# A change to a kernel

A Trainium2 kernel in raw Bass. Each change is traced through the code before it is run; then its result is given, and at the end why.

## The inputs

From the reference program:

~~~python
kernel_name = 'mk_xattn_ffn_d1_seqx_r8_7afb2b'
~~~

The reference program's inputs, by name, type and shape:

~~~text
x: float32 [4, 512, 128]
ctx_1024: float32 [4, 77, 128]
L0_xattn_Wq: float32 [128, 128]
L0_xattn_bq: float32 [128]
L0_xattn_Wk: float32 [128, 128]
L0_xattn_bk: float32 [128]
L0_xattn_Wv: float32 [128, 128]
L0_xattn_bv: float32 [128]
L0_ffn_w1: float32 [8, 512, 128]
L0_ffn_w2: float32 [8, 128, 256]
L0_ffn_router_w: float32 [8, 128]
~~~

## The kernel

This version passes the check below.

~~~python
import concourse.bass as bass
from concourse import mybir
from contextlib import ExitStack
def xattn_moe_kernel(
    nc: bass.Bass,
    x_rows: bass.AP,
    x_cols: bass.AP,
    key_pack: bass.AP,
    proj_pack: bass.AP,
    bv_row: bass.AP,
    w1_cols: bass.AP,
    w2_cols: bass.AP,
    out: bass.AP,
):
    fp32 = mybir.dt.float32
    fp32r = mybir.dt.float32r
    ALU = mybir.AluOpType
    ACT = mybir.ActivationFunctionType
    AX = mybir.AxisListType
    P = 128
    D = 128
    E = w2_cols.shape[1] // (2 * D)
    T = 512
    B = x_cols.shape[1] // T
    J = T // P
    KEYS = (key_pack.shape[1] - D - 2) // B
    S = 2 * E
    EPS = 1e-5
    FAR = 1e30
    BANKS = 2
    SIL = 4
    NY = 16
    NS = 4
    SPLIT_LAG = 10
    OUT_LAG = 12
    CPART = 4
    EP = E // CPART
    ctx = ExitStack()
    with ctx:
        def sb(name, shape, dt=fp32):
            return ctx.enter_context(nc.sbuf_tensor(name, shape, dt))
        def sem(name):
            return ctx.enter_context(nc.semaphore(name))
        x = sb("x", [P, B * J, D])
        xT = sb("xT", [D, B, T])
        kpack = sb("kpack", [D, B * KEYS + D + 2])
        ppack = sb("ppack", [D, 2 * D + E])
        bv = sb("bv", [KEYS, D])
        ctxT = kpack[:, 0:B * KEYS]
        wkT = kpack[:, B * KEYS:B * KEYS + D]
        bk = kpack[:, B * KEYS + D:B * KEYS + D + 1]
        bq = kpack[:, B * KEYS + D + 1:B * KEYS + D + 2]
        wq = ppack[:, 0:D]
        wvT = ppack[:, D:2 * D]
        wrT = ppack[:, 2 * D:2 * D + E]
        ident = sb("ident", [P, P])
        ones = sb("ones", [P, P])
        half_neg = sb("half_neg", [P, J])
        order = sb("order", [P, J, E])
        act_warm = sb("act_warm", [P, 1])
        wq_mean = sb("wq_mean", [D, 1])
        wq_scaled = sb("wq_scaled", [D, D])
        wq_c = sb("wq_c", [D, D])
        bq_rep = sb("bq_rep", [D, P])
        kT = sb("kT", [D, B * KEYS])
        mT = sb("mT", [D, B * KEYS])
        cbias = sb("cbias", [P, B * KEYS])
        v = sb("v", [KEYS, B, D])
        st = sb("st", [P, B * J, 6])
        mv = sb("mv", [P, B * J, 2])
        veps = sb("veps", [P, B * J])
        rstd = sb("rstd", [P, B * J])
        attn = sb("attn", [P, B * J, KEYS])
        nmax = sb("nmax", [P, B * J])
        esum = sb("esum", [P, B * J])
        rsum = sb("rsum", [P, B * J])
        eT = sb("eT", [KEYS, T])
        x2 = sb("x2", [P, J, D])
        st2 = sb("st2", [P, J, 6])
        mv2 = sb("mv2", [P, J, 2])
        veps2 = sb("veps2", [P, J])
        rstd2 = sb("rstd2", [P, J])
        xn2 = sb("xn2", [P, J, D])
        x2T = sb("x2T", [D, B, T])
        xh = sb("xh", [D, 2, T], fp32r)
        xl = sb("xl", [D, 2, T], fp32r)
        wr = sb("wr", [D, 2, E], fp32r)
        w1_hi = sb("w1_hi", [D, E, 4 * P], fp32r)
        w1_lo = sb("w1_lo", [D, E, 4 * P], fp32r)
        w2_hi = sb("w2_hi", [P, E, 2 * D], fp32r)
        w2_lo = sb("w2_lo", [P, E, 2 * D], fp32r)
        w2_raw = sb("w2_raw", [P, E, 2 * D])
        gates = sb("gates", [P, E, T])
        w1_raw = gates[:]
        top = sb("top", [P, J])
        top2 = sb("top2", [P, J])
        first1 = sb("first1", [P, J])
        first2 = sb("first2", [P, J])
        logits = sb("logits", [P, J, E])
        dist = sb("dist", [P, J, E])
        rest = sb("rest", [P, J, E])
        rest0 = sb("rest0", [P, J, E])
        mark1 = sb("mark1", [P, J, E])
        mark2 = sb("mark2", [P, J, E])
        pick1 = sb("pick1", [P, J, E])
        pick2 = sb("pick2", [P, J, E])
        picks = sb("picks", [P, J, E])
        tanh_h = sb("tanh_h", [P, J, E])
        den = sb("den", [P, J, E])
        rden = sb("rden", [P, J, E])
        prob = sb("prob", [P, J, E])
        psum_e = sb("psum_e", [P, J])
        rpsum = sb("rpsum", [P, J])
        probn = sb("probn", [P, J, E])
        comb = sb("comb", [P, E, J])
        combT = sb("combT", [E * J, P])
        silu = sb("silu", [P, SIL, T])
        y = sb("y", [P, NY, T])
        y_hi = sb("y_hi", [P, NS, T], fp32r)
        y_lo = sb("y_lo", [P, NS, T], fp32r)
        out_sb = sb("out_sb", [D, 2, T])
        comb_dram = nc.dram_tensor("comb_scratch", (B, E * J, P), fp32).ap()
        bank = [ctx.enter_context(nc.psum_tensor(f"bank{i}", [P, T], fp32)) for i in range(8)]
        gate_ps = bank[0:2]
        up_ps = bank[2:4]
        out_ps = bank[4]
        bank_e, bank_o, bank_r = bank[5], bank[6], bank[7]
        kT_ps, v_ps, m_ps, cb_ps = bank[0], bank[1], bank[2], bank[3]
        scores_ps = [bank_e, out_ps, bank[1], bank[3]]
        def parts(b):
            return [range(0, J // 2), range(J // 2, J)] if b == 0 else [range(J)]
        def attn_bank(b, j):
            return bank_r if b == 0 and j >= J // 2 else bank_e
        def value_bank(b, j):
            return bank[1] if b == 0 and j >= J // 2 else bank_o
        s_kpack, s_ppack, s_bv = sem("s_kpack"), sem("s_ppack"), sem("s_bv")
        s_rows = [sem(f"s_rows{b}") for b in range(B)]
        s_cols = [sem(f"s_cols{b}") for b in range(B)]
        s_w1 = [sem(f"s_w1_{e}") for e in range(E)]
        s_w2 = [sem(f"s_w2_{e}") for e in range(2)]
        s_ident0, s_ident, s_ones, s_half, s_order = (
            sem("s_ident0"), sem("s_ident"), sem("s_ones"), sem("s_half"), sem("s_order"))
        s_wqmean, s_wqc, s_bqrep = sem("s_wqmean"), sem("s_wqc"), sem("s_bqrep")
        s_kT_ps, s_kT = sem("s_kT_ps"), sem("s_kT")
        s_v_ps, s_v = sem("s_v_ps"), sem("s_v")
        s_m_ps, s_mT = sem("s_m_ps"), sem("s_mT")
        s_cb_ps, s_cbias = sem("s_cb_ps"), sem("s_cbias")
        s_wrhi, s_wrlo = sem("s_wrhi"), sem("s_wrlo")
        s_w1hi, s_w1lo, s_w2hi, s_w2lo = sem("s_w1hi"), sem("s_w1lo"), sem("s_w2hi"), sem("s_w2lo")
        s_st, s_mv, s_veps, s_rstd = sem("s_st"), sem("s_mv"), sem("s_veps"), sem("s_rstd")
        s_score_ps, s_score, s_nmax, s_exp, s_rsum = (
            sem("s_score_ps"), sem("s_score"), sem("s_nmax"), sem("s_exp"), sem("s_rsum"))
        s_eT_ps, s_eT, s_av = sem("s_eT_ps"), sem("s_eT"), sem("s_av")
        s_x2, s_st2, s_mv2, s_veps2, s_rstd2, s_xn2 = (
            sem("s_x2"), sem("s_st2"), sem("s_mv2"), sem("s_veps2"), sem("s_rstd2"), sem("s_xn2"))
        s_x2T_ps, s_x2T, s_xnT_ps, s_xh, s_xl = (
            sem("s_x2T_ps"), sem("s_x2T"), sem("s_xnT_ps"), sem("s_xh"), sem("s_xl"))
        s_logit_ps, s_logits, s_top, s_dist, s_tanh = sem("s_logit_ps"), sem("s_logits"), sem("s_top"), sem("s_dist"), sem("s_tanh")
        s_mark1, s_first1, s_pick1, s_rest0, s_top2, s_rest, s_mark2, s_first2, s_pick2, s_picks = (
            sem("s_mark1"), sem("s_first1"), sem("s_pick1"), sem("s_rest0"), sem("s_top2"), sem("s_rest"),
            sem("s_mark2"), sem("s_first2"), sem("s_pick2"), sem("s_picks"))
        s_den, s_rden, s_prob, s_psum, s_rpsum, s_probn = (
            sem("s_den"), sem("s_rden"), sem("s_prob"), sem("s_psum"), sem("s_rpsum"), sem("s_probn"))
        s_comb, s_combT_ps, s_combT, s_comb_out = (
            sem("s_comb"), sem("s_combT_ps"), sem("s_combT"), sem("s_comb_out"))
        s_gates = [sem(f"s_gates{c}") for c in range(CPART)]
        s_gate, s_up, s_silu, s_y, s_yc, s_yh, s_yl, s_down = (
            sem("s_gate"), sem("s_up"), sem("s_silu"), sem("s_y"), sem("s_yc"), sem("s_yh"), sem("s_yl"),
            sem("s_down"))
        s_final, s_out = sem("s_final"), sem("s_out")
        block = ctx.enter_context(nc.Block())
        KEY_PARTS = [(0, KEYS), (KEYS, B * KEYS)]
        def bcast(ap, n):
            return ap.unsqueeze(2).to_broadcast([P, J, n])
        @block.sync
        def _(sp):
            sp.dma_start(kpack[:], key_pack).then_inc(s_kpack, 16)
            sp.dma_start(xT[:, 0, :], x_cols[:, 0:T]).then_inc(s_cols[0], 16)
            sp.dma_start(bv[:], bv_row.to_broadcast([KEYS, D])).then_inc(s_bv, 16)
            def load_w1(e):
                sp.dma_start(w1_raw[:, e, :], w1_cols[:, e * 4 * P:(e + 1) * 4 * P]).then_inc(s_w1[e], 16)
            def load_w2(part):
                half = E // 2
                sp.dma_start(w2_raw[:, part * half:(part + 1) * half, :],
                             w2_cols[:, part * half * 2 * D:(part + 1) * half * 2 * D]).then_inc(s_w2[part], 16)
            def store(b):
                sp.wait_ge(s_final, b + 1)
                sp.dma_start(out[:, b * T:(b + 1) * T], out_sb[:, b % 2, :]).then_inc(s_out, 16)
            def load_rows(b):
                sp.dma_start(x[:, b * J:(b + 1) * J, :],
                             x_rows[:, b * J * D:(b + 1) * J * D]).then_inc(s_rows[b], 16)
            def load_cols(b):
                sp.dma_start(xT[:, b, :], x_cols[:, b * T:(b + 1) * T]).then_inc(s_cols[b], 16)
            load_rows(1)
            load_w1(0)
            load_rows(2)
            load_rows(3)
            load_cols(1)
            load_w1(1)
            load_cols(2)
            load_cols(3)
            load_w2(0)
            for e in range(2, E):
                load_w1(e)
            load_w2(1)
            for b in range(B):
                sp.wait_ge(s_combT, b + 1)
                sp.dma_start(comb_dram[b, :, :], combT[:]).then_inc(s_comb_out, 16)
                sp.wait_ge(s_comb_out, 16 * (b + 1))
                if b >= 1:
                    sp.wait_ge(s_yc, S * b)
                else:
                    sp.wait_ge(s_w1lo, E)
                for c in range(CPART):
                    src = comb_dram[b, c * EP * J:(c + 1) * EP * J, :].rearrange("r p -> (r p)")
                    sp.dma_start(gates[:, c * EP:(c + 1) * EP, :].rearrange("p e t -> p (e t)"),
                                 src.unsqueeze(0).to_broadcast([P, EP * T])).then_inc(s_gates[c], 16)
                if b >= 1:
                    store(b - 1)
            store(B - 1)
            sp.wait_ge(s_out, 16 * B)
        @block.gpsimd
        def _(pool):
            nc.gpsimd.memset(ident[:], 0.0).then_inc(s_ident0, 1)
            nc.gpsimd.memset(half_neg[:], -0.5).then_inc(s_half, 1)
            pool.wait_ge(s_ident0, 1)
            nc.gpsimd.affine_select(out=ident[:], in_=ident[:], compare_op=ALU.not_equal, fill=1.0, base=0,
                                    pattern=[[-1, P]], channel_multiplier=1).then_inc(s_ident, 1)
            pool.wait_ge(s_half, 1)
            def inverse_std(variance, v_eps, r_std, s_mid, n_mid, s_done, n_done):
                nc.gpsimd.tensor_scalar(v_eps, variance, EPS, None, ALU.add).then_inc(s_mid, n_done)
                pool.wait_ge(s_mid, n_mid)
                nc.gpsimd.tensor_tensor(r_std, v_eps, half_neg[:, 0:n_done], ALU.pow).then_inc(s_done, n_done)
            def first_norm(b):
                r = slice(b * J, (b + 1) * J)
                pool.wait_ge(s_mv, J * (b + 1))
                inverse_std(mv[:, r, 1], veps[:, r], rstd[:, r], s_veps, J * (b + 1), s_rstd, J)
            def second_norm(b):
                if b >= 1:
                    pool.wait_ge(s_xn2, J * b)
                for part in parts(b):
                    r, done = slice(part.start, part.stop), J * b + part.stop
                    pool.wait_ge(s_mv2, done)
                    inverse_std(mv2[:, r, 1], veps2[:, r], rstd2[:, r], s_veps2, done, s_rstd2, len(part))
            def split_w1(e):
                pool.wait_ge(s_w1[e], 16)
                pool.wait_ge(s_w1hi, e + 1)
                nc.gpsimd.tensor_tensor(w1_lo[:, e, :], w1_raw[:, e, :], w1_hi[:, e, :].bitcast(fp32),
                                        ALU.subtract).then_inc(s_w1lo, 1)
            def split_w2(e):
                pool.wait_ge(s_w2[e // (E // 2)], 16)
                pool.wait_ge(s_w2hi, e + 1)
                nc.gpsimd.tensor_tensor(w2_lo[:, e, :], w2_raw[:, e, :], w2_hi[:, e, :].bitcast(fp32),
                                        ALU.subtract).then_inc(s_w2lo, 1)
            first_norm(0)
            first_norm(1)
            first_norm(2)
            first_norm(3)
            split_w1(0)
            second_norm(0)
            for e in range(1, E):
                split_w1(e)
                split_w2(e - 1)
            split_w2(E - 1)
            for b in range(B):
                if b + 1 < B:
                    second_norm(b + 1)
                for s in range(S):
                    g = S * b + s
                    if s % (S // CPART) == 0:
                        pool.wait_ge(s_gates[s // (S // CPART)], 16 * (b + 1))
                    pool.wait_ge(s_y, g + 1)
                    nc.gpsimd.tensor_tensor(y[:, g % NY, :], y[:, g % NY, :], gates[:, s // 2, :],
                                            ALU.mult).then_inc(s_yc, 1)
        @block.scalar
        def _(act):
            act.dma_start(ppack[:], proj_pack).then_inc(s_ppack, 16)
            act.dma_start(x[:, 0:J, :], x_rows[:, 0:J * D]).then_inc(s_rows[0], 16)
            act.wait_ge(s_ones, 1)
            nc.scalar.activation(act_warm[:], ones[:, 0:1], ACT.Exp)
            def move_k(i):
                a, z = KEY_PARTS[i]
                act.wait_ge(s_kT_ps, i + 1)
                nc.scalar.activation(kT[:, a:z], kT_ps[:, a:z], ACT.Identity, bias=bk).then_inc(s_kT, 1)
            def move_keys(i):
                a, z = KEY_PARTS[i]
                act.wait_ge(s_m_ps, i + 1)
                nc.scalar.activation(mT[:, a:z], m_ps[:, a:z], ACT.Copy).then_inc(s_mT, 1)
                act.wait_ge(s_cb_ps, i + 1)
                nc.scalar.activation(cbias[:, a:z], cb_ps[:, a:z], ACT.Copy).then_inc(s_cbias, 1)
            def softmax_exp(b):
                for j in range(b * J, (b + 1) * J):
                    act.wait_ge(s_nmax, j + 1)
                    nc.scalar.activation(attn[:, j, :], attn[:, j, :], ACT.Exp, bias=nmax[:, j:j + 1],
                                         accum_out=esum[:, j:j + 1]).then_inc(s_exp, 1)
            def weights_hi(e):
                act.wait_ge(s_w1[e], 16)
                nc.scalar.activation(w1_hi[:, e, :], w1_raw[:, e, :], ACT.Copy).then_inc(s_w1hi, 1)
                act.wait_ge(s_w2[e // (E // 2)], 16)
                nc.scalar.activation(w2_hi[:, e, :], w2_raw[:, e, :], ACT.Copy).then_inc(s_w2hi, 1)
            def move_eT(b):
                if b >= 1:
                    act.wait_ge(s_av, J * b)
                for part in parts(b):
                    t = slice(part.start * P, part.stop * P)
                    act.wait_ge(s_eT_ps, J * b + part.stop)
                    nc.scalar.activation(eT[:, t], attn_bank(b, part.start)[0:KEYS, t],
                                         ACT.Copy).then_inc(s_eT, len(part))
            def move_x2T(b):
                act.wait_ge(s_x2T_ps, b + 1)
                nc.scalar.activation(x2T[:, b, :], bank_o[:], ACT.Copy).then_inc(s_x2T, 1)
            def round_x(b):
                for part in parts(b):
                    t = slice(part.start * P, part.stop * P)
                    act.wait_ge(s_xnT_ps, J * b + part.stop)
                    nc.scalar.activation(xh[:, b % 2, t], attn_bank(b, part.start)[:, t],
                                         ACT.Copy).then_inc(s_xh, len(part))
            def router_tanh(b):
                act.wait_ge(s_dist, b + 1)
                if b >= 1:
                    act.wait_ge(s_prob, b)
                nc.scalar.activation(tanh_h[:], dist[:], ACT.Tanh, scale=0.5).then_inc(s_tanh, 1)
            def move_combT(b):
                act.wait_ge(s_combT_ps, b + 1)
                if b >= 1:
                    act.wait_ge(s_comb_out, 16 * b)
                nc.scalar.activation(combT[:], bank_r[0:E * J, 0:P], ACT.Copy).then_inc(s_combT, 1)
            def silu_step(g):
                act.wait_ge(s_gate, g + 1)
                if g >= SIL:
                    act.wait_ge(s_y, g - SIL + 1)
                nc.scalar.activation(silu[:, g % SIL, :], gate_ps[g % 2][:], ACT.Silu).then_inc(s_silu, 1)
            def round_y(g):
                act.wait_ge(s_yc, g + 1)
                if g >= NS:
                    act.wait_ge(s_down, g - NS + 1)
                nc.scalar.activation(y_hi[:, g % NS, :], y[:, g % NY, :], ACT.Copy).then_inc(s_yh, 1)
            move_k(0)
            move_keys(0)
            move_k(1)
            softmax_exp(0)
            move_eT(0)
            weights_hi(0)
            move_keys(1)
            move_x2T(0)
            weights_hi(1)
            round_x(0)
            for b in range(1, B):
                softmax_exp(b)
            router_tanh(0)
            for b in range(B):
                for s in range(S):
                    g = S * b + s
                    silu_step(g)
                    if b == 0 and s < E - 2:
                        weights_hi(s + 2)
                    if g >= SPLIT_LAG:
                        round_y(g - SPLIT_LAG)
                    if s == 4:
                        move_combT(b)
                    if b + 1 < B:
                        if s == 1:
                            move_eT(b + 1)
                        if s == 6:
                            move_x2T(b + 1)
                        if s == 9:
                            round_x(b + 1)
                        if s == 12:
                            router_tanh(b + 1)
            for g in range(S * B - SPLIT_LAG, S * B):
                round_y(g)
        @block.vector
        def _(dve):
            nc.vector.memset(ones[:], 1.0).then_inc(s_ones, 1)
            for e in range(E):
                last = nc.vector.memset(order[:, :, e], float(E - e))
            last.then_inc(s_order, 1)
            def first_stats(b):
                dve.wait_ge(s_rows[b], 16)
                for j in range(b * J, (b + 1) * J):
                    nc.vector.bn_stats(st[:, j, :], x[:, j, :]).then_inc(s_st, 1)
                for j in range(b * J, (b + 1) * J):
                    dve.wait_ge(s_st, j + 1)
                    nc.vector.bn_aggr(mv[:, j, :], st[:, j, :]).then_inc(s_mv, 1)
            def centre_wq():
                dve.wait_ge(s_ppack, 16)
                nc.vector.tensor_scalar(wq_scaled[:], wq, 1.0 / D, None, ALU.mult, ALU.add,
                                        accum_out=wq_mean[:]).then_inc(s_wqmean, 1)
                dve.wait_ge(s_kpack, 16)
                dve.wait_ge(s_ones, 1)
                nc.vector.tensor_scalar(bq_rep[:], ones[:], bq, None, ALU.mult).then_inc(s_bqrep, 1)
                dve.wait_ge(s_wqmean, 1)
                nc.vector.tensor_scalar(wq_c[:], wq, wq_mean[:], None, ALU.subtract).then_inc(s_wqc, 1)
            def split_router():
                nc.vector.tensor_copy(wr[:, 0, :], wrT).then_inc(s_wrhi, 1)
                dve.wait_ge(s_wrhi, 1)
                nc.vector.tensor_tensor(wr[:, 1, :], wrT, wr[:, 0, :].bitcast(fp32), ALU.subtract).then_inc(s_wrlo, 1)
            def move_v():
                dve.wait_ge(s_v_ps, 1)
                dve.wait_ge(s_bv, 16)
                nc.vector.tensor_tensor(v[:], v_ps[0:KEYS, :].rearrange("k (b d) -> k b d", d=D),
                                        bv[:].unsqueeze(1).to_broadcast([KEYS, B, D]), ALU.add).then_inc(s_v, 1)
            def scale_scores(b):
                dve.wait_ge(s_score_ps, b + 1)
                dve.wait_ge(s_rstd, J * (b + 1))
                dve.wait_ge(s_cbias, 1 if b == 0 else 2)
                for j in range(J):
                    n = b * J + j
                    nc.vector.scalar_tensor_tensor(
                        out=attn[:, n, :], in0=scores_ps[b][:, j * KEYS:(j + 1) * KEYS], scalar=rstd[:, n:n + 1],
                        in1=cbias[:, b * KEYS:(b + 1) * KEYS], op0=ALU.mult, op1=ALU.add).then_inc(s_score, 1)
                for part in parts(b):
                    r = slice(b * J + part.start, b * J + part.stop)
                    dve.wait_ge(s_score, r.stop)
                    nc.vector.tensor_reduce(nmax[:, r], attn[:, r, :], AX.X, ALU.max,
                                            negate=True).then_inc(s_nmax, len(part))
            def invert_sum(b):
                dve.wait_ge(s_exp, J * (b + 1))
                nc.vector.reciprocal(rsum[:, b * J:(b + 1) * J], esum[:, b * J:(b + 1) * J]).then_inc(s_rsum, 1)
            def attend(b, part):
                dve.wait_ge(s_av, J * b + part.stop)
                dve.wait_ge(s_rsum, b + 1)
                if b >= 1:
                    dve.wait_ge(s_x2T_ps, b)
                for j in part:
                    n = b * J + j
                    nc.vector.scalar_tensor_tensor(
                        out=x2[:, j, :], in0=value_bank(b, j)[:, j * D:(j + 1) * D], scalar=rsum[:, n:n + 1],
                        in1=x[:, n, :], op0=ALU.mult, op1=ALU.add).then_inc(s_x2, 1)
            def second_stats(b, part):
                if b >= 1:
                    dve.wait_ge(s_veps2, J * b)
                for j in part:
                    dve.wait_ge(s_x2, J * b + j + 1)
                    nc.vector.bn_stats(st2[:, j, :], x2[:, j, :]).then_inc(s_st2, 1)
                for j in part:
                    dve.wait_ge(s_st2, J * b + j + 1)
                    nc.vector.bn_aggr(mv2[:, j, :], st2[:, j, :]).then_inc(s_mv2, 1)
            def normalise(b, part):
                dve.wait_ge(s_rstd2, J * b + part.stop)
                if b >= 1:
                    dve.wait_ge(s_xnT_ps, J * b)
                for j in part:
                    nc.vector.tensor_scalar(xn2[:, j, :], x2[:, j, :], mv2[:, j, 0:1], rstd2[:, j:j + 1],
                                            ALU.subtract, ALU.mult).then_inc(s_xn2, 1)
            def split_x(b):
                for part in parts(b):
                    t = slice(part.start * P, part.stop * P)
                    dve.wait_ge(s_xh, J * b + part.stop)
                    nc.vector.tensor_tensor(xl[:, b % 2, t], attn_bank(b, part.start)[:, t],
                                            xh[:, b % 2, t].bitcast(fp32), ALU.subtract).then_inc(s_xl, len(part))
            logit_parts = bank_r[:, 0:J * 2 * E].rearrange("p (j h e) -> p j e h", h=2, e=E)
            def r_logits(b):
                dve.wait_ge(s_logit_ps, b + 1)
                nc.vector.tensor_reduce(logits[:], logit_parts, AX.X, ALU.add).then_inc(s_logits, 1)
            def r_top(b):
                dve.wait_ge(s_logits, b + 1)
                nc.vector.tensor_reduce(top[:], logits[:], AX.X, ALU.max).then_inc(s_top, 1)
            def r_dist(b):
                dve.wait_ge(s_top, b + 1)
                nc.vector.tensor_tensor(dist[:], logits[:], bcast(top[:], E), ALU.subtract).then_inc(s_dist, 1)
            def r_mark1(b):
                dve.wait_ge(s_dist, b + 1)
                nc.vector.scalar_tensor_tensor(out=mark1[:], in0=dist[:], scalar=0.0, in1=order[:],
                                               op0=ALU.is_equal, op1=ALU.mult).then_inc(s_mark1, 1)
            def r_first1(b):
                dve.wait_ge(s_mark1, b + 1)
                nc.vector.tensor_reduce(first1[:], mark1[:], AX.X, ALU.max).then_inc(s_first1, 1)
            def r_pick1(b):
                dve.wait_ge(s_first1, b + 1)
                nc.vector.tensor_tensor(pick1[:], mark1[:], bcast(first1[:], E), ALU.is_equal).then_inc(s_pick1, 1)
            def r_rest0(b):
                dve.wait_ge(s_pick1, b + 1)
                nc.vector.scalar_tensor_tensor(out=rest0[:], in0=pick1[:], scalar=-FAR, in1=dist[:],
                                               op0=ALU.mult, op1=ALU.add).then_inc(s_rest0, 1)
            def r_top2(b):
                dve.wait_ge(s_rest0, b + 1)
                nc.vector.tensor_reduce(top2[:], rest0[:], AX.X, ALU.max).then_inc(s_top2, 1)
            def r_rest(b):
                dve.wait_ge(s_top2, b + 1)
                nc.vector.tensor_tensor(rest[:], rest0[:], bcast(top2[:], E), ALU.is_equal).then_inc(s_rest, 1)
            def r_mark2(b):
                dve.wait_ge(s_rest, b + 1)
                nc.vector.tensor_tensor(mark2[:], rest[:], order[:], ALU.mult).then_inc(s_mark2, 1)
            def r_first2(b):
                dve.wait_ge(s_mark2, b + 1)
                nc.vector.tensor_reduce(first2[:], mark2[:], AX.X, ALU.max).then_inc(s_first2, 1)
            def r_pick2(b):
                dve.wait_ge(s_first2, b + 1)
                nc.vector.tensor_tensor(pick2[:], mark2[:], bcast(first2[:], E), ALU.is_equal).then_inc(s_pick2, 1)
            def r_picks(b):
                dve.wait_ge(s_pick2, b + 1)
                nc.vector.tensor_tensor(picks[:], pick1[:], pick2[:], ALU.add).then_inc(s_picks, 1)
            def r_den(b):
                dve.wait_ge(s_tanh, b + 1)
                nc.vector.tensor_scalar(den[:], tanh_h[:], -1.0, 1.0, ALU.mult, ALU.add).then_inc(s_den, 1)
            def r_rden(b):
                dve.wait_ge(s_den, b + 1)
                nc.vector.reciprocal(rden[:], den[:]).then_inc(s_rden, 1)
            def r_prob(b):
                dve.wait_ge(s_rden, b + 1)
                nc.vector.scalar_tensor_tensor(out=prob[:], in0=tanh_h[:], scalar=1.0, in1=rden[:],
                                               op0=ALU.add, op1=ALU.mult).then_inc(s_prob, 1)
            def r_psum(b):
                dve.wait_ge(s_prob, b + 1)
                nc.vector.tensor_reduce(psum_e[:], prob[:], AX.X, ALU.add).then_inc(s_psum, 1)
            def r_rpsum(b):
                dve.wait_ge(s_psum, b + 1)
                nc.vector.reciprocal(rpsum[:], psum_e[:]).then_inc(s_rpsum, 1)
            def r_probn(b):
                dve.wait_ge(s_rpsum, b + 1)
                nc.vector.tensor_tensor(probn[:], prob[:], bcast(rpsum[:], E), ALU.mult).then_inc(s_probn, 1)
            def r_comb(b):
                dve.wait_ge(s_picks, b + 1)
                dve.wait_ge(s_probn, b + 1)
                if b >= 1:
                    dve.wait_ge(s_combT_ps, b)
                nc.vector.tensor_tensor(comb[:].rearrange("p e j -> p j e"), picks[:], probn[:],
                                        ALU.mult).then_inc(s_comb, 1)
            def multiply(g):
                dve.wait_ge(s_up, g + 1)
                dve.wait_ge(s_silu, g + 1)
                if g >= NY:
                    dve.wait_ge(s_yl, g - NY + 1)
                nc.vector.tensor_tensor(y[:, g % NY, :], up_ps[g % 2][:], silu[:, g % SIL, :],
                                        ALU.mult).then_inc(s_y, 1)
            def split_y(g):
                dve.wait_ge(s_yh, g + 1)
                if g >= NS:
                    dve.wait_ge(s_down, g - NS + 1)
                nc.vector.tensor_tensor(y_lo[:, g % NS, :], y[:, g % NY, :], y_hi[:, g % NS, :].bitcast(fp32),
                                        ALU.subtract).then_inc(s_yl, 1)
            def finish(b):
                dve.wait_ge(s_down, S * (b + 1))
                dve.wait_ge(s_x2T, b + 1)
                if b >= 2:
                    dve.wait_ge(s_out, 16 * (b - 1))
                nc.vector.tensor_tensor(out_sb[:, b % 2, :], out_ps[:], x2T[:, b, :], ALU.add).then_inc(s_final, 1)
            def router_slot(b, slot):
                if slot == 0:
                    r_logits(b)
                    r_top(b)
                    r_dist(b)
                if slot == 1:
                    r_mark1(b)
                    r_first1(b)
                if slot == 2:
                    r_pick1(b)
                    r_den(b)
                    r_rest0(b)
                    r_rden(b)
                if slot == 3:
                    r_top2(b)
                    r_prob(b)
                    r_rest(b)
                    r_psum(b)
                if slot == 4:
                    r_mark2(b)
                    r_rpsum(b)
                    r_first2(b)
                    r_probn(b)
                if slot == 5:
                    r_pick2(b)
                    r_picks(b)
                if slot == 6:
                    r_comb(b)
            centre_wq()
            first_stats(0)
            first_stats(1)
            scale_scores(0)
            first_stats(2)
            move_v()
            first_stats(3)
            invert_sum(0)
            for part in parts(0):
                attend(0, part)
                second_stats(0, part)
            dve.wait_ge(s_order, 1)
            split_router()
            for part in parts(0):
                normalise(0, part)
            scale_scores(1)
            split_x(0)
            for b in range(2, B):
                scale_scores(b)
            for b in range(1, B):
                invert_sum(b)
            for slot in range(7):
                router_slot(0, slot)
            for b in range(B):
                for s in range(S):
                    g = S * b + s
                    multiply(g)
                    if b + 1 < B:
                        if s == 4:
                            second_stats(b + 1, range(J))
                        if s == 8:
                            normalise(b + 1, range(J))
                        if s >= 12:
                            router_slot(b + 1, 2 * (s - 12))
                    if g >= SPLIT_LAG:
                        split_y(g - SPLIT_LAG)
                    if b + 1 < B:
                        if s == 3:
                            attend(b + 1, range(J))
                        if s == 10:
                            split_x(b + 1)
                        if 12 <= s < 15:
                            router_slot(b + 1, 2 * (s - 12) + 1)
                    if b >= 1 and s == OUT_LAG - 1:
                        finish(b - 1)
            for g in range(S * B - SPLIT_LAG, S * B):
                split_y(g)
            finish(B - 1)
        @block.tensor
        def _(pe):
            def project_keys(i):
                a, z = KEY_PARTS[i]
                nc.tensor.matmul(kT_ps[:, a:z], wkT, ctxT[:, a:z], start=True, stop=True).then_inc(s_kT_ps, 1)
            def fold_query(i):
                a, z = KEY_PARTS[i]
                pe.wait_ge(s_kT, i + 1)
                if i >= 1:
                    pe.wait_ge(s_mT, i)
                    pe.wait_ge(s_cbias, i)
                nc.tensor.matmul(m_ps[:, a:z], wq_c[:], kT[:, a:z], start=True, stop=True).then_inc(s_m_ps, 1)
                nc.tensor.matmul(cb_ps[:, a:z], bq_rep[:], kT[:, a:z], start=True, stop=True).then_inc(s_cb_ps, 1)
            def project_values():
                for b in range(B):
                    last = nc.tensor.matmul(v_ps[0:KEYS, b * D:(b + 1) * D], ctxT[:, b * KEYS:(b + 1) * KEYS], wvT,
                                            start=True, stop=True)
                last.then_inc(s_v_ps, 1)
            def score(b):
                pe.wait_ge(s_cols[b], 16)
                pe.wait_ge(s_mT, 1 if b == 0 else 2)
                for j in range(J):
                    last = nc.tensor.matmul(scores_ps[b][:, j * KEYS:(j + 1) * KEYS], xT[:, b, j * P:(j + 1) * P],
                                            mT[:, b * KEYS:(b + 1) * KEYS], start=True, stop=True)
                last.then_inc(s_score_ps, 1)
            def transpose_attn(b):
                if b >= 1:
                    pe.wait_ge(s_xl, J * b)
                for j in range(J):
                    pe.wait_ge(s_exp, J * (b if b == 0 else b + 1) + (j + 1 if b == 0 else 0))
                    nc.tensor.transpose(attn_bank(b, j)[0:KEYS, j * P:(j + 1) * P], attn[:, b * J + j, :],
                                        ident[:]).then_inc(s_eT_ps, 1)
            def weigh_values(b):
                pe.wait_ge(s_v, 1)
                if b >= 1:
                    pe.wait_ge(s_x2T, b)
                for part in parts(b):
                    pe.wait_ge(s_eT, J * b + part.stop)
                    for j in part:
                        nc.tensor.matmul(value_bank(b, j)[:, j * D:(j + 1) * D], eT[:, j * P:(j + 1) * P], v[:, b, :],
                                         start=True, stop=True).then_inc(s_av, 1)
            def transpose_x2(b):
                pe.wait_ge(s_x2, J * (b + 1))
                for j in range(J):
                    last = nc.tensor.transpose(bank_o[:, j * P:(j + 1) * P], x2[:, j, :], ident[:])
                last.then_inc(s_x2T_ps, 1)
            def transpose_xn(b):
                for part in parts(b):
                    pe.wait_ge(s_xn2, J * b + part.stop)
                    for j in part:
                        nc.tensor.transpose(attn_bank(b, j)[:, j * P:(j + 1) * P], xn2[:, j, :],
                                            ident[:]).then_inc(s_xnT_ps, 1)
            def route(b):
                pe.wait_ge(s_xl, J * (b + 1))
                pe.wait_ge(s_wrlo, 1)
                if b >= 1:
                    pe.wait_ge(s_combT, b)
                for j in range(J):
                    o = bank_r[:, j * 2 * E:(j + 1) * 2 * E]
                    t = slice(j * P, (j + 1) * P)
                    nc.tensor.matmul(o, xh[:, b % 2, t], wr[:].rearrange("d h e -> d (h e)"), start=True, stop=False)
                    last = nc.tensor.matmul(o[:, 0:E], xl[:, b % 2, t], wr[:, 0, :], start=False, stop=True)
                last.then_inc(s_logit_ps, 1)
            def transpose_comb(b):
                pe.wait_ge(s_comb, b + 1)
                nc.tensor.transpose(bank_r[0:E * J, 0:P], comb[:].rearrange("p e j -> p (e j)"),
                                    ident[:]).then_inc(s_combT_ps, 1)
            def expand(b, s):
                g = S * b + s
                e, h = s // 2, s % 2
                if s == 0:
                    pe.wait_ge(s_xl, J * (b + 1))
                if b == 0:
                    pe.wait_ge(s_w1lo, e + 1)
                    if s == 1:
                        pe.wait_ge(s_score, 4 * J)
                for o, at, free, done in ((gate_ps[g % 2], 2 * h, s_silu, s_gate), (up_ps[g % 2], 2 * h + 1, s_y, s_up)):
                    if g >= BANKS:
                        pe.wait_ge(free, g - BANKS + 1)
                    c = slice(at * P, (at + 1) * P)
                    nc.tensor.matmul(o[:], w1_hi[:, e, c], xh[:, b % 2, :], start=True, stop=False)
                    nc.tensor.matmul(o[:], w1_hi[:, e, c], xl[:, b % 2, :], start=False, stop=False)
                    nc.tensor.matmul(o[:], w1_lo[:, e, c], xh[:, b % 2, :], start=False, stop=True).then_inc(done, 1)
            def contract(g):
                b, s = g // S, g % S
                e, h = s // 2, s % 2
                pe.wait_ge(s_yl, g + 1)
                if b == 0:
                    pe.wait_ge(s_w2lo, e + 1)
                if s == 0:
                    if b >= 1:
                        pe.wait_ge(s_final, b)
                c = slice(h * D, (h + 1) * D)
                nc.tensor.matmul(out_ps[:], w2_hi[:, e, c], y_hi[:, g % NS, :], start=s == 0, stop=False)
                nc.tensor.matmul(out_ps[:], w2_hi[:, e, c], y_lo[:, g % NS, :], start=False, stop=False)
                nc.tensor.matmul(out_ps[:], w2_lo[:, e, c], y_hi[:, g % NS, :], start=False,
                                 stop=s == S - 1).then_inc(s_down, 1)
            pe.wait_ge(s_kpack, 16)
            project_keys(0)
            pe.wait_ge(s_wqc, 1)
            fold_query(0)
            score(0)
            project_keys(1)
            project_values()
            pe.wait_ge(s_ident, 1)
            transpose_attn(0)
            weigh_values(0)
            fold_query(1)
            score(1)
            transpose_x2(0)
            transpose_xn(0)
            pe.wait_ge(s_x2, J)
            score(2)
            route(0)
            score(3)
            for b in range(B):
                for s in range(S):
                    g = S * b + s
                    expand(b, s)
                    if g >= OUT_LAG:
                        contract(g - OUT_LAG)
                    if s == 4:
                        transpose_comb(b)
                    if b + 1 < B:
                        if s == 1:
                            transpose_attn(b + 1)
                        if s == 3:
                            weigh_values(b + 1)
                        if s == 6:
                            transpose_x2(b + 1)
                        if s == 9:
                            transpose_xn(b + 1)
                        if s == 11:
                            route(b + 1)
            for g in range(S * B - OUT_LAG, S * B):
                contract(g)
def kernel(**inputs):
    import numpy as np
    import concourse.bacc as bacc
    from concourse.bass_utils import run_bass_kernel_spmd
    x = np.asarray(inputs["x"])
    context = np.asarray(inputs["ctx_1024"])
    B, T, D = x.shape
    w1 = np.asarray(inputs["L0_ffn_w1"])
    w2 = np.asarray(inputs["L0_ffn_w2"])
    E = w1.shape[0]
    P = 128
    tokens = x.reshape(B * T, D)
    arrays = {
        "x_rows": tokens.reshape(B * T // P, P, D).transpose(1, 0, 2).reshape(P, -1),
        "x_cols": tokens.T,
        "key_pack": np.concatenate([context.reshape(-1, D).T, np.asarray(inputs["L0_xattn_Wk"]).T,
                                    np.asarray(inputs["L0_xattn_bk"])[:, None],
                                    np.asarray(inputs["L0_xattn_bq"])[:, None]], axis=1),
        "proj_pack": np.concatenate([np.asarray(inputs["L0_xattn_Wq"]), np.asarray(inputs["L0_xattn_Wv"]).T,
                                     np.asarray(inputs["L0_ffn_router_w"]).T], axis=1),
        "bv_row": np.asarray(inputs["L0_xattn_bv"])[None, :],
        "w1_cols": w1.reshape(E, 2, 2, P, D).transpose(4, 0, 2, 1, 3).reshape(D, -1),
        "w2_cols": w2.reshape(E, D, 2, P).transpose(3, 0, 2, 1).reshape(P, -1),
    }
    arrays = {name: np.ascontiguousarray(a) for name, a in arrays.items()}
    nc = bacc.Bacc("TRN2", target_bir_lowering=False, num_devices=1)
    args = {name: nc.dram_tensor(name, a.shape, mybir.dt.from_np(a.dtype), kind="ExternalInput").ap()
            for name, a in arrays.items()}
    out = nc.dram_tensor("out", (D, B * T), mybir.dt.float32, kind="ExternalOutput").ap()
    xattn_moe_kernel(nc, out=out, **args)
    r = run_bass_kernel_spmd(nc, [arrays], core_ids=[0])
    return np.ascontiguousarray(r.results[0]["out"].T).reshape(B, T, D)
~~~

## The check

Each version is built for the chip and then run in the instruction-level simulator with its race detector on. The run must end, and the outputs must be finite and agree with the reference within bounds. A version can fail by a data race, a semaphore race, a deadlock, NaN or inf, wrong values, a read of memory that it has not written, or a refusal by the build. The simulator fills memory that was never written with NaN and refuses most reads of bytes that still belong to an earlier tile.

## Change 1, to the kernel above

~~~diff
--- before.py
+++ after.py
@@ -34,6 +34,7 @@
     SPLIT_LAG = 10
     OUT_LAG = 12
     CPART = 4
+    NORM_AT = 4
     EP = E // CPART
     ctx = ExitStack()
     with ctx:
@@ -126,7 +127,7 @@
         out_ps = bank[4]
         bank_e, bank_o, bank_r = bank[5], bank[6], bank[7]
         kT_ps, v_ps, m_ps, cb_ps = bank[0], bank[1], bank[2], bank[3]
-        scores_ps = [bank_e, out_ps, bank[1], bank[3]]
+        scores_ps = [bank_e, out_ps, bank[3], bank[1]]
         def parts(b):
             return [range(0, J // 2), range(J // 2, J)] if b == 0 else [range(J)]
         def attn_bank(b, j):
@@ -255,15 +256,17 @@
             first_norm(0)
             first_norm(1)
             first_norm(2)
+            second_norm(0)
             first_norm(3)
             split_w1(0)
-            second_norm(0)
             for e in range(1, E):
                 split_w1(e)
                 split_w2(e - 1)
+                if e == NORM_AT:
+                    second_norm(1)
             split_w2(E - 1)
             for b in range(B):
-                if b + 1 < B:
+                if 1 <= b < B - 1:
                     second_norm(b + 1)
                 for s in range(S):
                     g = S * b + s
@@ -309,12 +312,11 @@
             def move_x2T(b):
                 act.wait_ge(s_x2T_ps, b + 1)
                 nc.scalar.activation(x2T[:, b, :], bank_o[:], ACT.Copy).then_inc(s_x2T, 1)
-            def round_x(b):
-                for part in parts(b):
-                    t = slice(part.start * P, part.stop * P)
-                    act.wait_ge(s_xnT_ps, J * b + part.stop)
-                    nc.scalar.activation(xh[:, b % 2, t], attn_bank(b, part.start)[:, t],
-                                         ACT.Copy).then_inc(s_xh, len(part))
+            def round_x(b, part):
+                t = slice(part.start * P, part.stop * P)
+                act.wait_ge(s_xnT_ps, J * b + part.stop)
+                nc.scalar.activation(xh[:, b % 2, t], attn_bank(b, part.start)[:, t],
+                                     ACT.Copy).then_inc(s_xh, len(part))
             def router_tanh(b):
                 act.wait_ge(s_dist, b + 1)
                 if b >= 1:
@@ -340,18 +342,22 @@
             move_k(1)
             softmax_exp(0)
             move_eT(0)
+            move_keys(1)
             weights_hi(0)
-            move_keys(1)
+            softmax_exp(1)
+            first, second = parts(0)
+            round_x(0, first)
+            round_x(0, second)
+            softmax_exp(2)
+            softmax_exp(3)
             move_x2T(0)
             weights_hi(1)
-            round_x(0)
-            for b in range(1, B):
-                softmax_exp(b)
-            router_tanh(0)
             for b in range(B):
                 for s in range(S):
                     g = S * b + s
                     silu_step(g)
+                    if g == 0:
+                        router_tanh(0)
                     if b == 0 and s < E - 2:
                         weights_hi(s + 2)
                     if g >= SPLIT_LAG:
@@ -364,7 +370,7 @@
                         if s == 6:
                             move_x2T(b + 1)
                         if s == 9:
-                            round_x(b + 1)
+                            round_x(b + 1, range(J))
                         if s == 12:
                             router_tanh(b + 1)
             for g in range(S * B - SPLIT_LAG, S * B):
@@ -443,12 +449,11 @@
                 for j in part:
                     nc.vector.tensor_scalar(xn2[:, j, :], x2[:, j, :], mv2[:, j, 0:1], rstd2[:, j:j + 1],
                                             ALU.subtract, ALU.mult).then_inc(s_xn2, 1)
-            def split_x(b):
-                for part in parts(b):
-                    t = slice(part.start * P, part.stop * P)
-                    dve.wait_ge(s_xh, J * b + part.stop)
-                    nc.vector.tensor_tensor(xl[:, b % 2, t], attn_bank(b, part.start)[:, t],
-                                            xh[:, b % 2, t].bitcast(fp32), ALU.subtract).then_inc(s_xl, len(part))
+            def split_x(b, part):
+                t = slice(part.start * P, part.stop * P)
+                dve.wait_ge(s_xh, J * b + part.stop)
+                nc.vector.tensor_tensor(xl[:, b % 2, t], attn_bank(b, part.start)[:, t],
+                                        xh[:, b % 2, t].bitcast(fp32), ALU.subtract).then_inc(s_xl, len(part))
             logit_parts = bank_r[:, 0:J * 2 * E].rearrange("p (j h e) -> p j e h", h=2, e=E)
             def r_logits(b):
                 dve.wait_ge(s_logit_ps, b + 1)
@@ -570,27 +575,30 @@
             scale_scores(0)
             first_stats(2)
             move_v()
-            first_stats(3)
             invert_sum(0)
             for part in parts(0):
                 attend(0, part)
                 second_stats(0, part)
+            first_stats(3)
+            first, second = parts(0)
+            normalise(0, first)
+            scale_scores(1)
+            normalise(0, second)
+            split_x(0, first)
+            scale_scores(2)
+            split_x(0, second)
+            scale_scores(3)
             dve.wait_ge(s_order, 1)
             split_router()
-            for part in parts(0):
-                normalise(0, part)
-            scale_scores(1)
-            split_x(0)
-            for b in range(2, B):
-                scale_scores(b)
             for b in range(1, B):
                 invert_sum(b)
-            for slot in range(7):
-                router_slot(0, slot)
             for b in range(B):
                 for s in range(S):
                     g = S * b + s
                     multiply(g)
+                    if b == 0 and s < 4:
+                        router_slot(0, 2 * s)
+                        router_slot(0, 2 * s + 1)
                     if b + 1 < B:
                         if s == 4:
                             second_stats(b + 1, range(J))
@@ -604,7 +612,7 @@
                         if s == 3:
                             attend(b + 1, range(J))
                         if s == 10:
-                            split_x(b + 1)
+                            split_x(b + 1, range(J))
                         if 12 <= s < 15:
                             router_slot(b + 1, 2 * (s - 12) + 1)
                     if b >= 1 and s == OUT_LAG - 1:
@@ -718,19 +726,21 @@
             project_values()
             pe.wait_ge(s_ident, 1)
             transpose_attn(0)
+            fold_query(1)
             weigh_values(0)
-            fold_query(1)
             score(1)
+            pe.wait_ge(s_cbias, 2)
+            score(2)
+            pe.wait_ge(s_x2, J)
+            score(3)
             transpose_x2(0)
             transpose_xn(0)
-            pe.wait_ge(s_x2, J)
-            score(2)
-            route(0)
-            score(3)
             for b in range(B):
                 for s in range(S):
                     g = S * b + s
                     expand(b, s)
+                    if g == 0:
+                        route(0)
                     if g >= OUT_LAG:
                         contract(g - OUT_LAG)
                     if s == 4:
~~~

### Trace

1. The diff, in order.
 - `NORM_AT = 4` is added.
 - `scores_ps` becomes `[bank_e, out_ps, bank[3], bank[1]]`: scores of b=2 go to bank 3, those of b=3 to bank 1.
 - GpSimd: `second_norm(0)` moves before `first_norm(3)`; `second_norm(1)` moves into the weight-split loop after e=4; the main loop keeps b=1 and b=2.
 - `round_x` and `split_x` take a part.
 - ScalarE prologue: `move_keys(1)` earlier, `softmax_exp(1..3)` interleaved with the halves of `round_x(0)`, `router_tanh(0)` after `silu_step(0)`.
 - VectorE prologue: `first_stats(3)` later, halves of `normalise`/`split_x` interleaved with `scale_scores`; router slots of b=0 move into steps 0 to 3.
 - TensorE: `fold_query(1)` before `weigh_values(0)`, scores 2 and 3 earlier, `route(0)` after `expand(0, 0)`.

2. Bank 3 for b=2. It was `cb_ps`. Can score(2) overwrite a bank that ScalarE still reads? `pe.wait_ge(s_cbias, 2)` stands directly before score(2), and s_cbias reaches 2 only when both copies from `cb_ps` have completed. Closed.

3. Bank 1 for b=3. It held `v_ps`, then the values of j=2,3 of batch 0. `pe.wait_ge(s_x2, J)` precedes score(3); s_x2=4 means all four attend instructions have completed, the last two of which read bank 1. `move_v` completed before that, because `weigh_values(0)` waits s_v 1. The reader uses the same list `scores_ps[b]`, so the swap is consistent.

4. Reuse of these banks by expand. g=0 takes banks 0 and 2: `kT_ps` was read before s_kT=2 (waited in `fold_query(1)`), `m_ps` before s_mT=2 (waited in score(1)). g=1 takes banks 1 and 3: `if s == 1: pe.wait_ge(s_score, 4 * J)` asks for 16, so scale_scores 0 to 3 have all read. Banks 1 and 3 are protected before either matmul group.

5. `fold_query(1)` before `weigh_values(0)`. It waits s_kT 2, s_mT 1, s_cbias 1. Does ScalarE supply them first? Its order is move_k(0), move_keys(0), move_k(1), softmax_exp(0), move_eT(0), move_keys(1). All three counts come before softmax_exp(0). move_eT(0) needs s_eT_ps 2 and 4 from `transpose_attn(0)`, which TensorE issues earlier. move_keys(1) needs `fold_query(1)`, which does not need weigh_values. No cycle.

6. VectorE prologue against GpSimd. GpSimd runs norms 0, 1, 2 (s_mv 4, 8, 12), then second_norm(0) (s_mv2 2, then 4), then first_norm(3) (s_mv 16). VectorE issues first_stats(2), the two attend/second_stats halves, then first_stats(3), then `normalise(0, first)` waiting s_rstd2 2. Each wait asks for work issued earlier on the other queue. scale_scores(1) needs s_rstd 8; scale_scores(3) needs 16, after first_norm(3). Closed.

7. The interleaved halves. VectorE: normalise first, scale_scores(1), normalise second, split first, scale_scores(2), split second, scale_scores(3). ScalarE: move_keys(1), weights_hi(0), softmax_exp(1), round first, round second, softmax_exp(2), (3).
 - scale_scores(1) needs s_score_ps 2 and s_cbias 2: score(1) needs only s_mT 2 and its DMA.
 - softmax_exp(1) needs s_nmax up to 8, from scale_scores(1).
 - round first needs s_xnT_ps 2. TensorE reaches `transpose_xn(0)` after score(2), score(3) and transpose_x2(0), which need s_cbias 2, s_x2 4 and the DMAs of the two scores; then s_xn2 2.
 - split first needs s_xh 2; softmax_exp(2) needs scale_scores(2), issued after split first, and ScalarE has already done round first. round second needs s_xn2 4, whose normalise precedes split first.
 Is there a cycle between scale_scores(2) and round second? Round second does not depend on scale_scores(2). None.

8. Bank conflicts among the halves. `attn_bank(0, j)` is bank 5 for j<2 and bank 7 for j>=2. TensorE may write bank 7 while ScalarE reads bank 5: different banks. split first reads bank 5 after s_xh 2, when the ScalarE read of bank 5 is over. The Trainium skill's PSUM page makes same-bank, same-quadrant reads by two engines a collision; here the s_xh wait separates each pair. Bank 5's earlier eT contents were read before s_eT, s_av, s_x2 and s_xn2, so `transpose_xn` cannot overtake that read.

9. `route(0)` after `expand(0, 0)`. It writes bank 7. Its `pe.wait_ge(s_xl, J * (b + 1))` gives s_xl 4, so split second has read bank 7, and that came after ScalarE's read. s_wrlo 1 comes from split_router, issued before the main loop on VectorE. invert_sum(1..3) needs s_exp 16, from softmax_exp(3), which ScalarE reaches before its loop.

10. Router of b=0 in the loop. Step 0: VectorE multiply(0) needs s_up 1 and s_silu 1; expand(0,0) needs s_xl 4 and s_w1lo 1, and `split_w1(0)` needs weights_hi(0). Then slot 0 needs s_logit_ps 1: route(0) comes straight after expand(0,0). s_dist=1 frees `router_tanh(0)` after silu_step(0). Step 1: multiply(1) needs silu_step(1), which follows the tanh and weights_hi(2); r_den needs s_tanh 1. Steps 2 and 3 run slots 4 to 7; slot 6 sets s_comb, slot 7 matches no branch. At step 4 TensorE's transpose_comb(0) and ScalarE's move_combT(0) find it supplied. `order` is waited for before the loop. Every added pair advances.

11. `second_norm(1)` at e=4 on GpSimd. By then w1 splits 0 to 4 (s_w1lo=5) and w2 splits 0 to 3 are issued. It waits s_xn2 4 and s_mv2 8. s_mv2 8 comes from second_stats(1) at VectorE step 4, needing multiply(4) and attend(1). Does anything there need GpSimd's later splits? expand(0,4) needs s_w1lo 3; multiply(4) needs s_silu 5, and ScalarE's weights_hi waits only for DMAs. attend(1) at step 3 needs s_av 8: transpose_attn(1) at step 1 (s_exp 8), move_eT(1) at step 1, weigh_values(1) at step 3 with s_x2T 1. All available. The first expand needing s_w1lo 6 is step 10, and contract first needs s_yl at step 12. The wait lifts, then splits 5 to 7 follow.

12. Overwrites by the earlier second_norm(1): rstd2 is last read by normalise(0), and s_xn2 4 covers that. veps2 was read by the first-batch pow before s_rstd2 4, which normalise waited for. mv2 is rewritten by second_stats(1) on VectorE after normalise(0); s_xnT_ps via s_xl and the later waits mean that read is long done. Main loop: `1 <= b < B - 1` gives b=1, 2, hence norms 2 and 3, so each batch is normalised exactly once.

13. Alias of `gates` and `w1_raw`: SP still waits s_w1lo E=8 before the gates DMA, and s_w1lo implies the w1_hi copies. s_w1lo 8 does not depend on gates, so the earlier combT causes no cycle. Later batches call `round_x(b + 1, range(J))` and `split_x(b + 1, range(J))`, which equal the single part of `parts(b)` for b>=1.

14. Weighing: no operand is new in kind and no memory is added. The riskiest access is score(3) into bank 1 followed by gate bank 1 at g=1; s_x2 4 closes the first and s_score 16 the second. The next is GpSimd blocking at e=4, closed by expand(0,4) needing only s_w1lo 3. The forecast is a pass.

Verdict before the run: it passes the check (chance of passing: 90 in 100).

### Result

The version passed the check.

## Why change 1 passed

A near version failed with a data race:

~~~text
PsumBankConflict: PSUM bank conflict (core 0): PE WRITE(bank3) and the earlier Activation READ(bank3) both use PSUM bank 3, partitions 0-31, and nothing orders them: the earlier instruction is Activation instruction #15 and engine PE is only synchronized with Activation instructions through #14.
Prior Instruction I-381 : ACT Activation wait:S[s_cb_ps]>=2 out=[dt.float32@cbias_set+77:[[308, 128], [1, 231]]] in=[dt.float32@bank3_set+77:[[512, 128], [1, 231]], 0, 1, 0] func=ActivationFunctionType.Copy  update:S[s_cbias]++1
[cut]
~~~

From that version to this one:

~~~diff
--- before.py
+++ after.py
@@ -128,5 +128,5 @@
         bank_e, bank_o, bank_r = bank[5], bank[6], bank[7]
         kT_ps, v_ps, m_ps, cb_ps = bank[0], bank[1], bank[2], bank[3]
-        scores_ps = [bank_e, out_ps, bank[1], bank[3]]
+        scores_ps = [bank_e, out_ps, bank[3], bank[1]]
         def parts(b):
             return [range(0, J // 2), range(J // 2, J)] if b == 0 else [range(J)]
@@ -597,6 +597,7 @@
                     g = S * b + s
                     multiply(g)
-                    if b == 0 and s < 7:
-                        router_slot(0, s)
+                    if b == 0 and s < 4:
+                        router_slot(0, 2 * s)
+                        router_slot(0, 2 * s + 1)
                     if b + 1 < B:
                         if s == 4:
@@ -729,7 +730,8 @@
             weigh_values(0)
             score(1)
+            pe.wait_ge(s_cbias, 2)
+            score(2)
+            pe.wait_ge(s_x2, J)
             score(3)
-            pe.wait_ge(s_x2, J)
-            score(2)
             transpose_x2(0)
             transpose_xn(0)
~~~

The easiest place to break was the early scores of batches 2 and 3, because the banks they take were just used for other results. Bank 3 is `cb_ps`, which ScalarE reads in the second `move_keys` copy. Here score(2) writes bank 3 only after `pe.wait_ge(s_cbias, 2)`, and that copy is what raises s_cbias to 2.

In the near version score(3) wrote bank 3 straight after score(1). The last ScalarE wait there was s_mT at 2, which covers the mT copy and not the cbias copy that follows it. The message names that pair: PE WRITE(bank3) against the Activation copy I-381, which reads bank 3 and updates s_cbias; PE was synchronized only through instruction #14 and the copy is #15. The change adds the missing wait; in this version the bank-3 score comes first and the bank-1 score follows `pe.wait_ge(s_x2, J)`, after attend has read bank 1.

In the kernel before this change, score(3) also wrote bank 3, but after route(0), whose `pe.wait_ge(s_xl, J * (b + 1))` rests on round_x(0), issued on ScalarE after move_keys(1). The rule, one bank and quadrant needs an ordering between engines, comes from the PSUM page and the message.

On a chip. No chip run of this version is shown, and a pass in the simulator leaves that open.

The trace in hindsight. The forecast was right. Step 2 decided it: it tied bank 3 to `pe.wait_ge(s_cbias, 2)`, the line whose absence the near run punishes. Step 3 closed bank 1 by s_x2 at 4 and step 4 the later expand writes by s_score at 16. Step 14 called score(3) into bank 1 the riskiest access; the near run shows bank 3 was the one that broke, which step 2 had closed. The run settles the doubts of steps 7, 10 and 11: no cycle among the half-batches, the paired router slots or the early second_norm(1).

To carry over. When an early matmul is moved onto a PSUM bank that an earlier stage used, find the last read of that bank by another engine and check that the matmul's engine waits on that read's own semaphore, or on an increment that rests on that read or on a later compute instruction of its engine, since a wait on the copy issued just before it does not cover it.
